# A change to a kernel

A Trainium2 kernel in raw Bass. Each change is traced through the code before it is run; then its result is given, and at the end why.

## The inputs

From the reference program:

~~~python
kernel_name = 'mk_flamingo_gated_d1_seqx_r8_8f1c74'
~~~

The reference program's inputs, by name, type and shape:

~~~text
x: float32 [64, 64, 128]
ctx_1024: float32 [64, 64, 128]
mask_BxS2_bk0: bool [64, 64]
g_xattn: float32 [1]
g_ffn: float32 [1]
L0_xattn_Wq: float32 [128, 1024]
L0_xattn_Wkv: float32 [128, 2048]
L0_xattn_Wout: float32 [1024, 128]
L0_xattn_bout: float32 [128]
L0_xattn_g_media: float32 [128]
L0_xattn_b_media: float32 [128]
L0_xattn_g_latent: float32 [128]
L0_xattn_b_latent: float32 [128]
L0_ffn_wqkv: float32 [2, 128, 1536]
L0_ffn_q_scale: float32 [2, 64]
L0_ffn_k_scale: float32 [2, 64]
L0_ffn_wo: float32 [2, 512, 128]
L0_ffn_ln_g: float32 [2, 128]
L0_ffn_ln_b: float32 [2, 128]
L0_ffn_w1: float32 [2, 128, 682]
L0_ffn_b1: float32 [2, 682]
L0_ffn_w2: float32 [2, 341, 128]
L0_ffn_b2: float32 [2, 128]
~~~

## The kernel

This version passes the check below. Parts that the changes do not touch are left out, as marked.

~~~python
import concourse.bass as bass
from concourse import mybir
from contextlib import ExitStack
fp32 = mybir.dt.float32
bf16 = mybir.dt.bfloat16
fp32r = mybir.dt.float32r
u8 = mybir.dt.uint8
ALU = mybir.AluOpType
ACT = mybir.ActivationFunctionType
AX = mybir.AxisListType
BATCH, SEQ, DIM = 64, 64, 128
P = 128
PAIRS = BATCH // 2
XH, DH = 16, 64
HPB = XH // 2
KEYS = 2 * SEQ
FH = 8
INNER = FH * DH
LAYERS = 2
HID = DIM * 4 * 2 // 3
HB = [(0, 128), (128, 128), (256, HID - 256)]
GROUP = 4
GROUPS = PAIRS // GROUP
EPS = 1e-5
# ... lines 25 to 30 stand in the diff
    if not isinstance(value, int) or value > 0:
        eng.wait_ge(sem, value)
def att_loop(eng, tile, base, n, lead_in):
    def need(sem, value, times=1):
        if not isinstance(value, int) or value > 0:
            eng.wait_ge(sem, base * times + value)
# ... lines 37 to 39 left out
    with eng.Fori(3, n // 2 - 1) as k:
# ... lines 41 to 45 left out
def mlp_need(eng, base, base3):
    def need(sem, value, triple=False):
        if not isinstance(value, int) or value > 0:
            eng.wait_ge(sem, (base3 if triple else base) + value)
# ... lines 50 to 58 left out
def moments(dve, stats, mean, var, tmp, n, sem, base):
    half = DIM // 2
    me, mo, ve_, vo = stats[:, 0:n, 1], stats[:, 0:n, 4], stats[:, 0:n, 2], stats[:, 0:n, 5]
    dve.tensor_tensor(tmp[:, 0:n], me, mo, ALU.subtract).then_inc(sem, 1)
    dve.wait_ge(sem, base + 1)
    dve.tensor_tensor(mean[:, 0:n], me, mo, ALU.add)
    dve.tensor_tensor(tmp[:, 0:n], tmp[:, 0:n], tmp[:, 0:n], ALU.mult)
    dve.tensor_tensor(var[:, 0:n], ve_, vo, ALU.add).then_inc(sem, 1)
    dve.wait_ge(sem, base + 2)
    dve.tensor_scalar(mean[:, 0:n], mean[:, 0:n], 0.5, None, ALU.mult)
    dve.tensor_scalar(tmp[:, 0:n], tmp[:, 0:n], 0.25, None, ALU.mult).then_inc(sem, 1)
    dve.wait_ge(sem, base + 3)
    dve.scalar_tensor_tensor(tmp[:, 0:n], var[:, 0:n], 1.0 / (2 * half), tmp[:, 0:n],
                             ALU.mult, ALU.add).then_inc(sem, 1)
    dve.wait_ge(sem, base + 4)
    dve.tensor_scalar(var[:, 0:n], tmp[:, 0:n], EPS, None, ALU.add).then_inc(sem, 1)
    dve.wait_ge(sem, base + 5)
def build(nc, x, ctx_t, mask, g_x, g_f, wq, wkv, wout, bout, g_media, b_media, g_latent, b_latent,
# ... lines 77 to 80 left out
    with stack:
        stack.enter_context(nc.allow_non_contiguous_dma(reason="parameters that lie one to a partition"))
        def sb(name, shape, dt=fp32):
            return stack.enter_context(nc.sbuf_tensor(name, shape, dt))
        def sem(name):
            return stack.enter_context(nc.semaphore(name))
        NB = 2 * pairs
        XC = sb("XC", [P, BATCH, DIM])
        X1 = sb("X1", [P, pairs, DIM])
        Y = XC[:, 0:pairs, :]
        XS = XC[:, PAIRS:BATCH, :].rearrange("p (k a) d -> p k (a d)", k=4)
        ident = sb("ident", [P, P])
        identb = sb("identb", [P, P], bf16)
        shift = sb("shift", [P, P])
        causal = sb("causal", [P, SEQ], bf16)
# ... lines 96 to 122 left out
        QP = sb("QP", [P, 2, 2, XH, SEQ])
        YT = sb("YT", [P, 2, XH, 2, SEQ])
        QPf = QP[:, :, :, :, :].rearrange("p a b h q -> p (a b h q)")
        YTf = YT[:, :, :, :, :].rearrange("p a h b q -> p (a h b q)")
        Wq = QPf[:, 0:XH * DH]
        Wkv = QPf[:, XH * DH:3 * XH * DH]
        Wout = QPf[:, 3 * XH * DH:4 * XH * DH].rearrange("p (c o) -> p c o", o=DIM)
        WT = YTf[:, 0:3 * XH * DH].rearrange("p (w c o) -> p w c o", w=3, o=DIM)
        mask_u8 = YTf[0:1, 3 * XH * DH:3 * XH * DH + NB * SEQ // 4].bitcast(u8).rearrange("p (b s) -> p b s", s=SEQ)
        Pr = sb("Pr", [P, 4, 4, KEYS])
        PTh = sb("PTh", [P, 2, 512], fp32r)
        PTl = sb("PTl", [P, 2, 512], fp32r)
# ... lines 135 to 143 stand in the diff
        W2 = sb("W2", [P, 3, DIM])
        b1a = sb("b1a", [P, 3])
        b1g = sb("b1g", [P, 3])
        b2t = sb("b2t", [P, DIM])
        lng = sb("lng", [P, 1])
        lnb = sb("lnb", [P, 1])
        rot = sb("rot", [P, 4, DH])
# ... lines 151 to 172 stand in the diff
        fr = sb("fr", [P, 2, 4, 2])
        PTf = YTf[:, 1024:1536].rearrange("p (c n) -> p c n", n=P)
        OTf = YTf[:, 2048:2560].rearrange("p (c n) -> p c n", n=P)
        ST2 = sb("ST2", [P, GROUP, 6])
        MV = sb("MV", [P, GROUP, 2])
        ve = sb("ve", [P, GROUP])
        rs = sb("rs", [P, GROUP])
# ... lines 180 to 186 left out
        banks = stack.enter_context(nc.psum_tensor("bank", [P, 8, 512], fp32))
        bank = [banks[:, i, :] for i in range(8)]
# ... lines 189 to 199 left out
        s_tanh, s_cb = sem("gates_ready"), sem("bf16_constants")
# ... lines 201 to 208 left out
        s_lw = sem("attention_weights_loaded")
# ... lines 210 to 212 left out
        s_ready = sem("layer_input_tiles")
        s_rt = sem("rotary_tables_built")
        s_bn = sem("row_statistics")
        s_ws = sem("attention_weights_split")
        s_w1 = sem("mlp_weights_split")
# ... lines 218 to 223 stand in the diff
            sp.dma_start(ident[:, :], ident_d).then_inc(s_id, 16)
            sp.dma_start(Wq[:, :], wq).then_inc(s_wq, 16)
            for i, r in enumerate((slice(0, FIRST), slice(FIRST, NB))):
                sp.dma_start(XC[0:SEQ, r, :], ctx_t[r].rearrange("b s d -> s b d")).then_inc(s_in[i], 16)
                sp.dma_start(XC[SEQ:P, r, :], x[r].rearrange("b s d -> s b d")).then_inc(s_in[i], 16)
                if i == 0:
                    sp.dma_start(Wkv[:, :], wkv).then_inc(s_wk, 16)
                    sp.dma_start(Wout[:, :, :], wout.rearrange("(c p) o -> p c o", p=P)).then_inc(s_wo_, 16)
            sp.dma_start(X1[:, :, :], x.rearrange("(t b) s d -> (b s) t d", b=2)).then_inc(s_xp, 16)
# ... lines 233 to 239 stand in the diff
            def load_mlp(lay):
                sp.dma_start(W1raw, w1[bass.ds(lay, 1)].rearrange("l p n -> (l p) n")).then_inc(s_mw, 16)
                w2l = w2[bass.ds(lay, 1)].rearrange("l k o -> (l k) o")
                b1l = b1[bass.ds(lay, 1), :].rearrange("l k -> k l")
                for j, (h0, hn_) in enumerate(HB):
                    sp.dma_start(W2[0:hn_, j, :], w2l[h0:h0 + hn_, :]).then_inc(s_mw, 16)
# ... lines 246 to 261 stand in the diff
                    sp.wait_ge(s_fin, g1)
                else:
                    sp.wait_ge(s_fin_last, 1)
                r = slice(g0 * GROUP, g1 * GROUP)
                sp.dma_start(out.rearrange("(t b) s d -> (b s) t d", b=2)[:, r, :], Y[:, r, :]).then_inc(s_out, 16)
            sp.wait_ge(s_out, 16 * len(stores))
# ... lines 268 to 275 left out
        s_st, s_ag, s_v1, s_r1 = sem("x_stats"), sem("x_aggr"), sem("x_var_eps"), sem("x_rstd")
        s_v2, s_r2, s_r3 = sem("x_var2"), sem("x_rstd2"), sem("x_rstd_product")
        s_KXh = sem("keys_high")
        s_KT, s_KTe, s_KX = sem("keys_transposed"), sem("keysT_in_sbuf"), sem("keys_copied")
# ... lines 280 to 294 stand in the diff
                  "nh": "m_high_part", "nl": "m_low_part"}
        M = {k: sem(v) for k, v in mnames.items()}
        @block.tensor
        def _(pe):
            pe.wait_ge(s_id, 16)
            pe.wait_ge(s_wq, 16)
            for g in range(6):
                if g == 2:
                    pe.wait_ge(s_wk, 16)
                for i in range(4):
                    blk = 4 * (g % 2) + i
                    src = Wq if g < 2 else Wkv
                    c = (blk + (HPB if g >= 4 else 0)) * P
                    last = nc.tensor.transpose(bank[g][:, i * P:(i + 1) * P], src[:, c:c + P], ident[:, :])
# ... lines 309 to 387 left out
            pe.wait_ge(s_cb, 2)
# ... lines 389 to 407 left out
            with pe.Fori(1, pairs // 2 - 2) as k:
                body(k * 2)
            body(pairs - 4)
            body(pairs - 2)
            body(pairs)
            def att_tile(need, t, p):
                q = 1 - p
# ... lines 415 to 440 stand in the diff
                    last.then_inc(A["wo"], 1)
                if valid(t - 1, pairs):
                    j = t - 1
                    need(A["ote"], j - 1)
                    need(A["sc"], j + 1)
                    for c in range(8):
# ... lines 447 to 452 stand in the diff
                    need(A["res"], j)
                    for c in range(4):
# ... lines 455 to 465 stand in the diff
                    need(A["sb"], j)
                    for e in range(2):
                        nc.tensor.matmul(bank[5 + e][:, 0:256].rearrange("p (c k) -> p c k", c=4), identb[:, :],
                                         causal[:, None, :].to_broadcast([P, 4, SEQ]),
                                         start=True, stop=False, skip_group_check=True)
                    for c in range(4):
                        for e in range(2):
                            for b in range(2):
                                r = slice(64 * e, 64 * e + 64)
                                last = nc.tensor.matmul(
                                    bank[5 + e][64 * b:64 * b + 64, c * SEQ:(c + 1) * SEQ],
                                    FT[r, c, 64 * b:64 * b + 64], FT[r, 4 + c, 64 * b:64 * b + 64],
                                    start=False, stop=(c == 3), skip_group_check=True)
                    last.then_inc(A["s"], 1)
                if valid(t - 2, pairs):
                    j = t - 2
# ... lines 482 to 495 stand in the diff
                    need(M["hc"], g + 1)
                    ytile = Y[:, bass.ds(g * GROUP, GROUP), :]
                    hb = bank[0][:, :].rearrange("p (t d) -> p t d", t=GROUP)
                    nc.tensor.matmul(hb[:, :, DIM // 2:], shift[:, :], ytile[:, :, DIM // 2:],
                                     start=True, stop=True).then_inc(M["h"], 1)
            def mlp_transposed(need, g):
                if valid(g, groups):
                    need(M["hn"], g + 1)
                    need(M["te"], g)
                    for k in range(GROUP):
                        last = nc.tensor.transpose(bank[1][:, k * P:(k + 1) * P], hn[:, k, :], ident[:, :])
                    last.then_inc(M["t"], 1)
            def mlp_group(need, g, p):
                if valid(g, groups):
                    need(M["nl"], g + 1)
                    for k, (h0, hw) in enumerate(HB):
# ... lines 512 to 534 left out
            with pe.Fori(0, LAYERS) as lay:
# ... lines 536 to 538 left out
                pe.wait_ge(s_lw, lay * (16 * LW) + 16 * LW)
                pe.wait_ge(s_ws, lay * 2 + 2)
# ... lines 541 to 554 left out
        def _(act):
            act.dma_start(mask_u8[:, :, :], mask[None, :, :]).then_inc(s_msk, 16)
            for dst, src in ((G[0:SEQ, :], g_media[None, :].to_broadcast([SEQ, DIM])),
                             (G[SEQ:P, :], g_latent[None, :].to_broadcast([SEQ, DIM])),
                             (Bt[0:SEQ, :], b_media[None, :].to_broadcast([SEQ, DIM])),
                             (Bt[SEQ:P, :], b_latent[None, :].to_broadcast([SEQ, DIM]))):
                act.dma_start(dst, src).then_inc(s_gb, 16)
# ... lines 562 to 568 stand in the diff
                             (yc[:, 0, 2:2 + LAYERS], ln_b.rearrange("l p -> p l"))):
                act.dma_start(dst, src).then_inc(s_ctab, 16)
            for g in (0, 2, 4):
                act.wait_ge(s_tr, g + 1)
                act.activation(WT[:, g // 2, 0:4, :], bank[g][:, :], ACT.Copy).then_inc(s_wta, 1)
            for g in (0, 2):
                act.wait_ge(s_pa, g + 1)
                act.activation(Am[:, g // 2:8:2, :], bank[g][:, :], ACT.Copy).then_inc(s_aa, 1)
            for g in (0, 2):
# ... lines 578 to 584 stand in the diff
                act.wait_ge(s_KT, t + 1)
                wait(act, s_S, 4 * (t - 1))
                wait(act, s_Q, 4 * (t - 1))
                kb = bank[KT_BANK][:, 0:2 * KEYS]
                act.activation(KT[:, par, :, :], kb, ACT.Copy).then_inc(s_KTe, 1)
            def queries_out(t, par, c):
                act.wait_ge(s_Q, 4 * t + c + 1)
                wait(act, s_S, 4 * (t - 1))
                src = bank[Q_BANK[c % 2]][:, :].rearrange("p (h b q) -> p b h q", h=4, b=2)
                act.activation(QP[:, par, :, 4 * c:4 * c + 4, :], src, ACT.Copy).then_inc(s_Qe, 1)
            def probsT_out(n, uu):
                act.wait_ge(s_PT, n + 1)
                wait(act, s_Y, n - 1)
                act.activation(PTh[:, uu % 2, :], bank[PT_BANK][:, :], ACT.Copy).then_inc(s_PTe, 1)
            def keys_high(t, par):
                act.wait_ge(s_KN, t + 1)
                wait(act, s_Y, 4 * (t - 1))
                act.activation(KXh[:, par, :, :], KN[:, par, :, :], ACT.Copy).then_inc(s_KXh, 1)
            def exps(n, uu):
                act.wait_ge(s_sub, n + 1)
                act.activation(Pr[:, uu, :, :], Pr[:, uu, :, :], ACT.Exp, scale=X_SCALE).then_inc(s_exp, 1)
            def mixed_out(t, par, uu):
# ... lines 607 to 609 left out
                src = bank[Y_BANK][:, :].rearrange("p (h q) -> p h q", q=SEQ)
                act.activation(YT[:, par, 8 * half:8 * half + 8, b, :], src, ACT.Copy).then_inc(s_Ye, 1)
# ... lines 612 to 633 left out
            body(0)
            with act.Fori(1, pairs // 2 - 2) as k:
                body(k * 2)
# ... lines 637 to 643 stand in the diff
                if valid(t - 2, pairs):
                    j = t - 2
                    need(A["sb"], j + 1)
                    act.activation(Pf[:, p, :, :, :], Pf[:, p, :, :, :], ACT.Exp, scale=F_SCALE).then_inc(A["e"], 1)
                if valid(t - 3, pairs):
# ... lines 649 to 661 stand in the diff
                if valid(t - 1, pairs):
# ... lines 663 to 701 stand in the diff
                    act.activation(bank[0][:, :].rearrange("p (t d) -> p t d", t=GROUP)[:, :, 0:DIM // 2],
                                   Y[:, bass.ds(g * GROUP, GROUP), 0:DIM // 2], ACT.Copy).then_inc(M["hc"], 1)
            def mlp_transposed_out(need, g):
                if valid(g, groups):
                    need(M["t"], g + 1)
                    need(M["nl"], g)
                    act.activation(nT[:, :], bank[1][:, :], ACT.Identity, bias=lnb[:, 0:1],
                                   scale=lng[:, 0:1]).then_inc(M["te"], 1)
            def mlp_group(need, g, p):
                if valid(g, groups):
                    for k, (h0, hw) in enumerate(HB):
# ... lines 713 to 719 left out
            def mlp_weights_high(lay):
                act.wait_ge(s_mw, lay * (16 * MW) + 16 * MW)
                act.activation(W1h[:, :], W1raw, ACT.Copy).then_inc(s_w1, 1)
            def layer(lay):
                need = mlp_need(act, lay * groups, lay * (3 * groups))
                def lead_in(att_need, late):
                    if late == -1:
                        mlp_weights_high(lay)
                    if late == 0:
                        att_need(A["res"], GROUP)
                        att_need(A["rot"], pairs)
# ... lines 731 to 736 left out
                att_loop(act, att_tile, lay * pairs, pairs, lead_in)
                mlp_loop(act, mlp_group, need, groups)
            with act.Fori(0, LAYERS) as lay:
# ... lines 740 to 745 stand in the diff
                dve.wait_ge(s_st, t + 1)
                dve.memset(scratch[:, 5:6], 0.0)
                for b in range(2):
# ... lines 749 to 751 left out
                dve.tensor_scalar(V1[:, par, :], MX[:, par, :, 1], EPS, None, ALU.add).then_inc(s_v1, 1)
            def second_variance(t, par):
                dve.wait_ge(s_r1, t + 1)
                dve.tensor_tensor(V2[:, par, :], R1[:, par, :], R1[:, par, :], ALU.mult).then_inc(s_v2, 1)
                dve.wait_ge(s_v2, 3 * t + 1)
                dve.tensor_tensor(V2[:, par, :], V2[:, par, :], MX[:, par, :, 1], ALU.mult).then_inc(s_v2, 1)
                dve.wait_ge(s_v2, 3 * t + 2)
                dve.tensor_scalar(V2[:, par, :], V2[:, par, :], EPS, None, ALU.add).then_inc(s_v2, 1)
            def latents_rstd(t, par):
                dve.wait_ge(s_r2, t + 1)
                dve.tensor_tensor(R1[SEQ:P, par, :], R1[SEQ:P, par, :], R2[SEQ:P, par, :],
                                  ALU.mult).then_inc(s_r3, 1)
# ... lines 764 to 771 left out
            def softmax_first(n, uu):
                dve.wait_ge(s_S, n + 1)
                sv = bank[S_BANK[uu % 2]][:, :].rearrange("p (h k) -> p h k", h=4)
                dve.tensor_reduce(mx[:, uu, :], sv, AX.X, ALU.max).then_inc(s_max, 1)
                dve.wait_ge(s_max, n + 1)
                wait(dve, s_PT, n - 3)
                dve.tensor_tensor(Pr[:, uu, :, :], sv, mx[:, uu, :, None].to_broadcast([P, 4, KEYS]),
                                  ALU.subtract).then_inc(s_sub, 1)
            def softmax_second(n, uu):
                dve.wait_ge(s_exp, n + 1)
                dve.tensor_reduce(sm[:, uu, :], Pr[:, uu, :, :], AX.X, ALU.add).then_inc(s_sum, 1)
                dve.wait_ge(s_sum, n + 1)
                dve.reciprocal(rc[:, uu, :], sm[:, uu, :]).then_inc(s_rec, 1)
            def add_cross(t):
# ... lines 786 to 788 left out
                dve.scalar_tensor_tensor(x1, bank[OUT_BANK][:, 0:DIM], tg[:, 0:1], x1,
                                         ALU.mult, ALU.add).then_inc(s_xa, 1)
            def x1_stats(t):
                dve.wait_ge(s_xa, t + 1)
                dve.memset(scratch[:, 5:6], 0.0)
                dve.bn_stats(ST1[:, :], X1[:, bass.ds(t, 1), :]).then_inc(s_bn, 1)
# ... lines 795 to 798 left out
                dve.tensor_scalar(VX1[:, :], MX1[:, 1:2], EPS, None, ALU.add).then_inc(s_xv, 1)
            def x1_normalise(t):
                dve.wait_ge(s_xr, t + 1)
                dve.tensor_scalar(Y[:, bass.ds(t, 1), :].rearrange("p o d -> p (o d)"),
                                  X1[:, bass.ds(t, 1), :].rearrange("p o d -> p (o d)"),
                                  MX1[:, 0:1], RX1[:, :], ALU.subtract, ALU.mult).then_inc(s_ready, 1)
            def probsT_split(n, uu):
                dve.wait_ge(s_PTe, n + 1)
                wait(dve, s_Y, n - 1)
                dve.tensor_tensor(PTl[:, uu % 2, :], bank[PT_BANK][:, :], PTh[:, uu % 2, :].bitcast(fp32),
                                  ALU.subtract).then_inc(s_PTl, 1)
# ... lines 810 to 831 left out
            dve.tensor_scalar(bout_t[:, :], bout_t[:, :], tg[:, 0:1], None, ALU.mult).then_inc(s_set, 1)
# ... lines 833 to 865 left out
            with dve.Fori(2, pairs // 2 - 2) as k:
                body(k * 2)
            body(pairs - 4)
            body(pairs - 2)
            body(pairs)
# ... lines 871 to 876 stand in the diff
                    j = t - 2
                    need(A["e"], j + 1)
                    dve.tensor_reduce(fs[:, p, :, :], Pf[:, p, :, :, :], AX.X, ALU.add).then_inc(A["su"], 1)
                    need(A["su"], j + 1)
                    dve.reciprocal(fr[:, p, :, :], fs[:, p, :, :]).then_inc(A["r"], 1)
# ... lines 882 to 904 stand in the diff
                    dve.tensor_tensor(hTl[:, q, :], bank[2][:, 0:P], hTh[:, q, :].bitcast(fp32),
                                      ALU.subtract).then_inc(A["hl"], 1)
                if valid(t - 1, pairs):
                    j = t - 1
                    need(A["s"], j + 1)
                    need(A["pt"], j - 1)
                    sv = banks[:, 5:7, 0:256].rearrange("p e (c k) -> p e c k", c=4)
                    dve.tensor_reduce(fm[:, q, :, :].rearrange("p c e -> p e c"), sv, AX.X, ALU.max).then_inc(A["m"], 1)
                    need(A["m"], j + 1)
                    dve.tensor_tensor(Pf[:, q, :, :, :].rearrange("p c e k -> p e c k"), sv,
                                      fm[:, q, :, :].rearrange("p c e -> p e c")[:, :, :, None]
                                      .to_broadcast([P, 2, 4, SEQ]), ALU.subtract).then_inc(A["sb"], 1)
            def mlp_stats(need, g):
                if valid(g, groups):
                    need(M["h"], g + 1)
                    hb = bank[0][:, :].rearrange("p (t d) -> p t d", t=GROUP)
                    for k in range(GROUP):
# ... lines 922 to 929 left out
                    dve.tensor_scalar(ve[:, :], MV[:, :, 1], EPS, None, ALU.add).then_inc(M["ve"], 1)
# ... lines 931 to 939 left out
            def mlp_split(need, g):
                if valid(g, groups):
# ... lines 942 to 945 left out
                    dve.tensor_tensor(nTl[:, :], nT[:, :], nTh[:, :].bitcast(fp32),
                                      ALU.subtract).then_inc(M["nl"], 1)
            def mlp_group(need, g, p):
                mlp_normed(need, g + 1)
                if valid(g, groups):
                    for k, (h0, hw) in enumerate(HB):
                        need(M["g"], 3 * g + k + 1, True)
                        need(M["d"], g - 1)
                        dve.scalar_tensor_tensor(u[0:hw, p, k, :], bank[2 + k][0:hw, :], b1a[0:hw, k:k + 1],
                                                 ge[0:hw, k, :], ALU.add, ALU.mult).then_inc(M["u"], 1)
                mlp_split(need, g + 1)
                mlp_stats(need, g + 2)
                if valid(g - 1, groups):
# ... lines 959 to 961 left out
                    dve.tensor_tensor(y, bank[3][:, :].rearrange("p (t d) -> p t d", t=GROUP), y,
                                      ALU.add).then_inc(M["res"], 1)
                if valid(g - 1, groups):
# ... lines 965 to 967 left out
                    dve.tensor_tensor(y, y, b2t[:, None, :].to_broadcast([P, GROUP, DIM]), ALU.add).then_inc(s_ready, GROUP)
            with dve.Fori(0, LAYERS) as lay:
# ... lines 970 to 973 left out
                def lead_in(att_need, late):
                    if late == -pairs:
                        dve.wait_ge(s_lw, lay * (16 * LW) + 16 * LW)
# ... lines 977 to 982 left out
                        dve.wait_ge(s_pm, 2)
# ... lines 984 to 986 left out
                        dve.tensor_copy(lnb[:, :], lnp[:, bass.ds(lay + LAYERS, 1)]).then_inc(s_rt, 1)
# ... lines 988 to 995 left out
                dve.wait_ge(A["res"], li + pairs)
# ... lines 997 to 1000 left out
            dve.wait_ge(s_ready, (LAYERS + 1) * pairs)
            r = slice(pairs - GROUP, pairs)
            dve.scalar_tensor_tensor(Y[:, r, :], Y[:, r, :], tg[:, 1:2], X1[:, r, :],
# ... lines 1004 to 1010 stand in the diff
                pool.wait_ge(s_v1, t + 1)
                pool.tensor_tensor(R1[:, par, :], V1[:, par, :], mhb[:, 0:2], ALU.pow).then_inc(s_r1, 1)
            def rows_rstd2(t, par):
                pool.wait_ge(s_v2, 3 * t + 3)
                pool.tensor_tensor(R2[:, par, :], V2[:, par, :], mhb[:, 0:2], ALU.pow).then_inc(s_r2, 1)
            def scale_keys(t, par):
# ... lines 1017 to 1019 left out
                pool.tensor_tensor(KN[:, par, :, :], XN[:, par, :, :], G[:, None, :].to_broadcast([P, 2, DIM]),
                                   ALU.mult).then_inc(s_KG, 1)
                pool.wait_ge(s_KG, t + 1)
                pool.tensor_tensor(KN[:, par, :, :], KN[:, par, :, :], Bt[:, None, :].to_broadcast([P, 2, DIM]),
                                   ALU.add).then_inc(s_KN, 1)
            def keys_low(t, par):
                pool.wait_ge(s_KXh, t + 1)
                pool.tensor_tensor(KXl[:, par, :, :], KN[:, par, :, :], KXh[:, par, :, :].bitcast(fp32),
                                   ALU.subtract).then_inc(s_KX, 1)
            def add_bias(t):
                x1 = X1[:, bass.ds(t, 1), :].rearrange("p o d -> p (o d)")
                pool.tensor_tensor(x1, x1, bout_t[:, :], ALU.add).then_inc(s_xb, 1)
            def x1_rstd(t):
                pool.wait_ge(s_xv, t + 1)
# ... lines 1034 to 1040 stand in the diff
            pool.wait_ge(s_msk, 16)
            pool.tensor_scalar(mask_row[:, :, :], mask_u8[:, :, :], NEG, 0.0, ALU.mult, ALU.add).then_inc(s_mr, 1)
            rows_rstd(0, 0)
            rows_rstd(1, 1)
# ... lines 1045 to 1051 left out
            pool.tensor_copy(lnp[:, :], yc[:, 0, 0:2 * LAYERS]).then_inc(s_pm, 1)
            rows_rstd2(2, 0)
            def body(t0):
                for dt in range(2):
                    t = t0 + dt
                    par = dt
                    for uu in range(4):
# ... lines 1059 to 1069 left out
                        if valid(t, pairs):
                            pool.wait_ge(s_rec, n + 1)
                            pool.tensor_tensor(Pr[:, uu, :, :], Pr[:, uu, :, :],
                                               rc[:, uu, :, None].to_broadcast([P, 4, KEYS]), ALU.mult).then_inc(s_pn, 1)
# ... lines 1074 to 1084 left out
            def att_tile(need, t, p):
                q = 1 - p
                if valid(t - 2, pairs):
                    j = t - 2
                    need(A["r"], j + 1)
                    pool.tensor_tensor(Pf[:, p, :, :, :], Pf[:, p, :, :, :],
                                       fr[:, p, :, :, None].to_broadcast([P, 4, 2, SEQ]), ALU.mult).then_inc(A["pn"], 1)
                if valid(t, pairs):
                    need(A["rot"], t + 1)
                    need(A["f"], t - 1)
                    for o, s_ in ((0, 32), (32, 0)):
                        last = pool.tensor_tensor(qr[p][:, :, :, o:o + 32], rab[p][:, :, 0, :, o:o + 32],
                                                  rab[p][:, :, 1, :, s_:s_ + 32], ALU.add)
                    last.then_inc(A["ad"], 1)
                    need(A["y0"], t + 1)
                    pool.tensor_tensor(rt[:, :], rn[:, p, :], rn[:, p, :], ALU.mult).then_inc(A["nw"], 1)
# ... lines 1101 to 1107 stand in the diff
                    need(A["ad"], t + 1)
                    x = qr[p][:, :, :, :].rearrange("p w h d -> p (w h) d")
                    pool.tensor_tensor(x, x, rn[:, p, :, None].to_broadcast([P, 2 * FH, DH]),
                                       ALU.mult).then_inc(A["sc"], 1)
            def mlp_rstd(need, g):
                if valid(g, groups):
                    need(M["ve"], g + 1)
                    pool.tensor_tensor(rs[:, :], ve[:, :], mhb[:, 0:GROUP], ALU.pow).then_inc(M["rs"], 1)
            def mlp_group(need, g, p):
                mlp_rstd(need, g + 2)
            def last_group(need, g, p):
                mlp_rstd(need, g + 2)
                if valid(g - 2, groups):
                    r = bass.ds((g - 2) * GROUP, GROUP)
                    pool.wait_ge(s_ready, (g - 1) * GROUP + LAYERS * pairs)
                    pool.tensor_tensor(scratch[:, 7:8], mhb[:, 0:1], mhb[:, 0:1], ALU.add)
                    pool.tensor_tensor(Y[:, r, :], Y[:, r, :], tg[:, None, 1:2].to_broadcast([P, GROUP, DIM]),
                                       ALU.mult).then_inc(s_gated, 1)
                    pool.wait_ge(s_gated, (g - 2) + 1)
                    pool.tensor_tensor(Y[:, r, :], Y[:, r, :], X1[:, r, :], ALU.add).then_inc(s_fin, 1)
# ... lines 1128 to 1134 left out
                att_loop(pool, att_tile, lay * pairs, pairs, lead_in)
                mlp_rstd(need, 1)
                mlp_loop(pool, group, need, groups)
            with pool.Fori(0, LAYERS - 1) as lay:
# ... lines 1139 to 1145 stand in the diff
    import numpy as np
    ident = np.eye(P, dtype=np.float32)
    shift = np.zeros((P, P), np.float32)
    for o in range(P):
        if o % SEQ:
            shift[o - 1, o] = 1.0
    q = np.arange(P)[:, None] % SEQ
    causal = np.where(q < np.arange(SEQ)[None, :], np.float32(NEG), np.float32(0.0)).astype(np.float32)
    half = np.arange(0, DH, 2, dtype=np.float32)
    freqs = np.arange(SEQ, dtype=np.float32)[:, None] * (1.0 / 10000.0 ** (half / DH)).astype(np.float32)[None, :]
    freqs = np.concatenate([freqs, freqs], -1)
    base = (half + 0.4 * DH) / (1.4 * DH)
    power = (np.arange(SEQ, dtype=np.float32) - SEQ // 2) / 32.0
    scale = base[None, :] ** power[:, None]
    scale = np.concatenate([scale, scale], -1)
    cos, sin = np.cos(freqs), np.sin(freqs)
    sign = np.where(np.arange(DH) < DH // 2, -1.0, 1.0)[None, :]
    rot = np.stack([cos * scale, cos / scale, sign * sin * scale, sign * sin / scale], 1).astype(np.float32)
# ... lines 1164 to 1184 left out
~~~

## The check

Each version is built for the chip and then run in the instruction-level simulator with its race detector on. The run must end, and the outputs must be finite and agree with the reference within bounds. A version can fail by a data race, a semaphore race, a deadlock, NaN or inf, wrong values, a read of memory that it has not written, or a refusal by the build. The simulator fills memory that was never written with NaN and refuses most reads of bytes that still belong to an earlier tile.

## Change 1, to the kernel above

~~~diff
--- before.py
+++ after.py
@@ -25,6 +25,8 @@
 NEG = -1e30
 X_SCALE = DH ** -0.5
 F_SCALE = 8.0
+NEWTON_SCALE = 2.0 ** (2.0 / 3.0)
+NEWTON_CONST = 1.5 * 2.0 ** (1.0 / 3.0)
 def valid(i, n):
     return not isinstance(i, int) or 0 <= i < n
 def wait(eng, sem, value):
@@ -135,9 +137,9 @@
         mx = sb("mx", [P, 4, 4])
         sm = sb("sm", [P, 4, 4])
         rc = sb("rc", [P, 4, 4])
-        Wqkv = sb("Wv", [P, INNER])
-        Wh = sb("Wh", [P, 2 * INNER], fp32r)
-        Wl = sb("Wl", [P, 2 * INNER], fp32r)
+        Wvraw = sb("Wv", [P, INNER])
+        Wh = sb("Wh", [P, 3 * INNER], fp32r)
+        Wl = sb("Wl", [P, 3 * INNER], fp32r)
         Wo = sb("Wo", [P, FH // 2, DIM])
         W1h = sb("W1h", [P, 2 * HID], fp32r)
         W1l = sb("W1l", [P, 2 * HID], fp32r)
@@ -151,22 +153,23 @@
         qks = sb("qks", [P, 2, DH])
         RT = sb("RT", [P, 2, 2, DH])
         yc = sb("yc", [P, 2, DIM])
-        hT = sb("hT", [P, 2, P])
         hTh = sb("hTh", [P, 2, P], fp32r)
         hTl = sb("hTl", [P, 2, P], fp32r)
         sq = XS[:, 0, :].rearrange("p (h d) -> p h d", d=DH)
+        ssc = sb("ssc", [P, 2, 16, 2])
         ss = sb("ss", [P, 2, 16])
         rl = sb("rl", [P, 16])
         rn = sb("rn", [P, 2, 16])
         rt = sb("rt", [P, 16])
-        c15 = sb("c15", [P, 16])
+        cn = sb("cn", [P, 16])
         rab = [XS[:, 2:4, :].rearrange("p a n -> p (a n)").rearrange("p (w j h d) -> p w j h d", w=2, j=2, d=DH),
                QPf[:, 2048:4096].rearrange("p (w j h d) -> p w j h d", w=2, j=2, d=DH)]
         qr = [XS[:, 1, :].rearrange("p (w h d) -> p w h d", w=2, d=DH),
               sb("qr", [P, 2, FH, DH])]
         Wraw = XS[:, 1, :]
         FT = YTf[:, 0:1024].rearrange("p (c n) -> p c n", n=P)
-        V = sb("V", [P, 2, 2, 4, DH])
+        V = sb("V", [P, 2, FH, DH])
+        VX = sb("VX", [P, 2, 4, DH])
         Pf = sb("Pf", [P, 2, 4, 2, SEQ])
         fm = sb("fm", [P, 2, 4, 2])
         fs = sb("fs", [P, 2, 4, 2])
@@ -218,6 +221,15 @@
         s_pm = sem("pool_constants")
         s_XN = sem("tokens_normalised")
         LW, MW = 5, 11
+        label = {"yc": "copied", "h": "hT_psum", "he": "hT_sbuf", "hl": "hT_low_part", "qk": "qk_psum",
+                 "sqd": "q_squares", "sqk": "k_squares", "ssd": "norms2", "cl": "norms2_clipped",
+                 "ln": "norms2_log", "y0": "inv_norms_first", "nw": "inv_norms_steps", "rotk": "k_cos_and_sin_parts",
+                 "rot": "q_cos_and_sin_parts", "ad": "qk_rotated", "sc": "qk_scaled",
+                 "v": "v_psum", "ve": "v_sbuf", "vx": "v_other_half", "f": "qkT_psum", "fe": "qkT_sbuf",
+                 "s": "f_scores", "m": "f_max", "sb": "f_shifted", "e": "f_exp", "su": "f_sum",
+                 "r": "f_rec", "pn": "f_probs", "pt": "f_probsT_psum", "pte": "f_probsT_sbuf",
+                 "o": "f_outT_psum", "ote": "f_outT_sbuf", "wo": "f_proj", "res": "f_residual"}
+        A = {k: sem(v) for k, v in label.items()}
         RAW_FREE = 3 * PAIRS // 4
         @block.sync
         def _(sp):
@@ -233,7 +245,7 @@
             def load_attention(lay):
                 wl = wqkv[bass.ds(lay, 1)].rearrange("l p n -> (l p) n")
                 sp.dma_start(Wraw, wl[:, 0:2 * INNER]).then_inc(s_lw, 16)
-                sp.dma_start(Wqkv[:, :], wl[:, 2 * INNER:]).then_inc(s_lw, 16)
+                sp.dma_start(Wvraw[:, :], wl[:, 2 * INNER:]).then_inc(s_lw, 16)
                 sp.dma_start(Wo[:, :, :], wo[bass.ds(lay, 1)].rearrange("l (c p) o -> p (l c) o", p=P)).then_inc(s_lw, 16)
                 sp.dma_start(qks[:, 0, :], q_scale[bass.ds(lay, 1), :].to_broadcast([P, DH])).then_inc(s_lw, 16)
                 sp.dma_start(qks[:, 1, :], k_scale[bass.ds(lay, 1), :].to_broadcast([P, DH])).then_inc(s_lw, 16)
@@ -246,16 +258,51 @@
                     sp.dma_start(b1a[0:hn_, j:j + 1], b1l[h0:h0 + hn_, :]).then_inc(s_mw, 16)
                     sp.dma_start(b1g[0:hn_, j:j + 1], b1l[HID + h0:HID + h0 + hn_, :]).then_inc(s_mw, 16)
                 sp.dma_start(b2t[:, :], b2[bass.ds(lay, 1), :].to_broadcast([P, DIM])).then_inc(s_mw, 16)
+            def shifted_tile(base, t, p):
+                sp.wait_ge(s_pm, 2)
+                if not isinstance(t, int) or t >= 2:
+                    sp.wait_ge(A["h"], base + t - 1)
+                y = Y[:, bass.ds(t, 1), :].rearrange("p o d -> p (o d)")
+                sp.dma_start(yc[:, p, 0:64], y[:, 0:64]).then_inc(A["yc"], 16)
+                sp.dma_start(yc[1:64, p, 64:P], y[0:63, 64:P]).then_inc(A["yc"], 16)
+                sp.dma_start(yc[65:P, p, 64:P], y[64:127, 64:P]).then_inc(A["yc"], 16)
+            def crossed_values(base, t, p):
+                sp.wait_ge(A["ve"], base + t + 1)
+                for e in range(2):
+                    src = V[64 - 64 * e:P - 64 * e, p, :, :].rearrange("p (c e) d -> p c e d", e=2)[:, :, e, :]
+                    sp.dma_start(VX[64 * e:64 * e + 64, p, :, :], src).then_inc(A["vx"], 16)
+            def first_shifted_tiles(base):
+                sp.wait_ge(s_ready, base + GROUP)
+                shifted_tile(base, 0, 0)
+                shifted_tile(base, 1, 1)
+            def moved_tiles(base):
+                sp.wait_ge(s_ready, base + pairs)
+                shifted_tile(base, 2, 0)
+                shifted_tile(base, 3, 1)
+                for t in range(2):
+                    crossed_values(base, t, t)
+                    shifted_tile(base, t + 4, t)
+                with sp.Fori(1, pairs // 2 - 2) as k:
+                    for dt in range(2):
+                        crossed_values(base, k * 2 + dt, dt)
+                        shifted_tile(base, k * 2 + (4 + dt), dt)
+                for t in range(pairs - 4, pairs):
+                    crossed_values(base, t, t % 2)
             sp.wait_ge(s_XN, min(RAW_FREE, pairs))
             load_attention(0)
+            sp.wait_ge(s_pm, 2)
+            first_shifted_tiles(0)
             sp.wait_ge(s_A, 1)
             load_mlp(0)
+            moved_tiles(0)
             with sp.Fori(1, LAYERS) as lay:
                 sp.wait_ge(s_A, lay * 1 + 1)
                 load_attention(lay)
+                first_shifted_tiles(lay * pairs)
                 sp.wait_ge(s_M, lay * 1 + 1)
                 sp.wait_ge(s_ready, lay * pairs + pairs)
                 load_mlp(lay)
+                moved_tiles(lay * pairs)
             stores = [(g, g + 2) for g in range(0, groups - 2, 2)] + [(groups - 2, groups - 1), (groups - 1, groups)]
             for g0, g1 in stores:
                 if g1 < groups:
@@ -280,15 +327,6 @@
         s_OUT, s_xa, s_x1 = sem("cross_out"), sem("cross_out_added"), sem("x1_ready")
         S_BANK, Q_BANK, PT_BANK, Y_BANK, OUT_BANK, KT_BANK = (0, 1), (2, 3), 4, 5, 6, 7
         STEPS = 4 * pairs
-        label = {"yc": "copied", "h": "hT_psum", "he": "hT_sbuf", "hl": "hT_low_part", "qk": "qk_psum",
-                 "sqd": "q_squares", "sqk": "k_squares", "ssd": "norms2", "cl": "norms2_clipped",
-                 "ln": "norms2_log", "y0": "inv_norms_first", "nw": "inv_norms_steps", "rotk": "k_cos_and_sin_parts",
-                 "rot": "q_cos_and_sin_parts", "ad": "qk_rotated", "sc": "qk_scaled",
-                 "v": "v_psum", "ve": "v_sbuf", "f": "qkT_psum", "fe": "qkT_sbuf",
-                 "s": "f_scores", "m": "f_max", "sb": "f_shifted", "e": "f_exp", "su": "f_sum",
-                 "r": "f_rec", "pn": "f_probs", "pt": "f_probsT_psum", "pte": "f_probsT_sbuf",
-                 "o": "f_outT_psum", "ote": "f_outT_sbuf", "wo": "f_proj", "res": "f_residual"}
-        A = {k: sem(v) for k, v in label.items()}
         mnames = {"hc": "m_unshifted", "h": "m_shifted", "bs": "m_stats", "ba": "m_aggr", "ve": "m_var_eps", "rs": "m_rstd",
                   "hn": "m_normed", "t": "m_normedT", "te": "m_normedT_sbuf", "a": "m_up", "g": "m_gelu",
                   "u": "m_gated", "d": "m_down", "res": "m_residual",
@@ -415,26 +453,15 @@
                 if valid(t, pairs):
                     need(A["hl"], t + 1)
                     need(A["rot"], t)
+                    need(A["sqk"], t)
                     for w in range(2):
                         for k, (l, r) in enumerate(((hTh, Wh), (hTh, Wl), (hTl, Wh))):
                             last = nc.tensor.matmul(bank[w][:, :], l[:, p, :], r[:, w * 512:(w + 1) * 512],
                                                     start=(k == 0), stop=(k == 2))
                     last.then_inc(A["qk"], 1)
-                if valid(t - 1, pairs):
-                    j = t - 1
-                    need(A["hl"], j + 1)
-                    wv = Wqkv[:, :].rearrange("p (c e d) -> p c e d", e=2, d=DH)
-                    nc.tensor.matmul(bank[2][:, 0:8], identb[:, :], identb[:, 0:8], start=True, stop=True)
-                    for b in range(2):
-                        for e in range(2):
-                            last = nc.tensor.matmul(
-                                bank[2][64 * e:64 * e + 64, b * 256:(b + 1) * 256].rearrange("p (c d) -> p c d", d=DH),
-                                hT[:, q, 64 * b:64 * b + 64], wv[:, :, e, :], start=True, stop=True)
-                    last.then_inc(A["v"], 1)
                 if valid(t - 3, pairs):
                     j = t - 3
                     need(A["ote"], j + 1)
-                    need(A["pte"], j + 1)
                     for c in range(4):
                         last = nc.tensor.matmul(bank[7][:, 0:DIM], OTf[:, c, :], Wo[:, c, :],
                                                 start=(c == 0), stop=(c == 3))
@@ -447,6 +474,13 @@
                         last = nc.tensor.transpose(bank[3 + c // 4][:, (c % 4) * P:(c % 4 + 1) * P],
                                                    qr[q][:, c // 4, 2 * (c % 4):2 * (c % 4) + 2, :], ident[:, :])
                     last.then_inc(A["f"], 1)
+                if valid(t - 1, pairs):
+                    j = t - 1
+                    need(A["hl"], j + 1)
+                    for k, (l, r) in enumerate(((hTh, Wh), (hTh, Wl), (hTl, Wh))):
+                        last = nc.tensor.matmul(bank[2][:, :], l[:, q, :], r[:, 2 * INNER:],
+                                                start=(k == 0), stop=(k == 2))
+                    last.then_inc(A["v"], 1)
                 if valid(t - 2, pairs):
                     j = t - 2
                     need(A["pn"], j + 1)
@@ -455,11 +489,9 @@
                         last = nc.tensor.transpose(bank[7][:, c * P:(c + 1) * P], Pf[:, p, c, :, :], ident[:, :])
                     last.then_inc(A["pt"], 1)
                 if valid(t + 1, pairs):
-                    need(A["yc"], t + 2)
+                    need(A["yc"], 48 * (t + 2), 48)
                     need(A["ve"], t)
-                    nc.tensor.matmul(bank[2][0:64, 0:P], yc[:, q, 0:64], ident[:, :], start=True, stop=True)
-                    nc.tensor.matmul(bank[2][64:P, 0:P], yc[:, q, 64:P], shift[:, :],
-                                     start=True, stop=True).then_inc(A["h"], 1)
+                    nc.tensor.transpose(bank[2][:, 0:P], yc[:, q, :], ident[:, :]).then_inc(A["h"], 1)
                 if valid(t - 1, pairs):
                     j = t - 1
                     need(A["fe"], j + 1)
@@ -482,14 +514,16 @@
                     need(A["pte"], j + 1)
                     need(A["fe"], min(j + 2, pairs) if isinstance(j, int) else j + 2)
                     need(A["ve"], j + 1)
+                    need(A["vx"], 32 * (j + 1), 32)
                     nc.tensor.matmul(bank[3][:, 0:8], identb[:, :], identb[:, 0:8], start=True, stop=True)
                     for c in range(4):
                         for b in range(2):
                             for e in range(2):
                                 r = slice(64 * e, 64 * e + 64)
+                                v = V[r, p, 2 * c + e, :] if b == e else VX[r, p, c, :]
                                 last = nc.tensor.matmul(
-                                    bank[3 + e][r, c * P + 64 * b:c * P + 64 * b + 64],
-                                    V[r, p, b, c, :], PTf[r, c, 64 * b:64 * b + 64], start=True, stop=True)
+                                    bank[3][r, c * P + 64 * b:c * P + 64 * b + 64],
+                                    v, PTf[r, c, 64 * b:64 * b + 64], start=True, stop=True)
                     last.then_inc(A["o"], 1)
             def mlp_shifted(need, g):
                 if valid(g, groups):
@@ -562,7 +596,7 @@
             for dst, src in ((bout_t[:, :], bout[None, :].to_broadcast([P, DIM])),
                              (gates[:, 0:1], g_x[None, :].to_broadcast([P, 1])),
                              (gates[:, 1:2], g_f[None, :].to_broadcast([P, 1])),
-                             (hT[:, 0, 0:SEQ], causal_d),
+                             (qr[1][:, 0, 0, :], causal_d),
                              (shift[:, :], shift_d),
                              (rot[:, :, :], rot_d),
                              (yc[:, 0, 0:LAYERS], ln_g.rearrange("l p -> p l")),
@@ -578,7 +612,7 @@
                 act.wait_ge(s_pb, g + 1)
                 act.activation(Bm[:, g // 2:8:2, :], bank[4 + g][:, :], ACT.Copy).then_inc(s_ba, 1)
             act.wait_ge(s_ctab, 16 * N_CONST)
-            act.activation(causal[:, :], hT[:, 0, 0:SEQ], ACT.Copy).then_inc(s_cb, 1)
+            act.activation(causal[:, :], qr[1][:, 0, 0, :], ACT.Copy).then_inc(s_cb, 1)
             act.activation(identb[:, :], ident[:, :], ACT.Copy).then_inc(s_cb, 1)
             act.activation(tg[:, :], gates[:, :], ACT.Tanh).then_inc(s_tanh, 1)
             def keysT_out(t, par):
@@ -637,7 +671,8 @@
             body(pairs - 4)
             body(pairs - 2)
             act.wait_ge(s_lw, 16 * LW)
-            act.activation(Wh[:, :], Wraw, ACT.Copy).then_inc(s_ws, 1)
+            act.activation(Wh[:, 0:2 * INNER], Wraw, ACT.Copy)
+            act.activation(Wh[:, 2 * INNER:], Wvraw[:, :], ACT.Copy).then_inc(s_ws, 1)
             body(pairs)
             def att_tile(need, t, p):
                 q = 1 - p
@@ -649,13 +684,17 @@
                     j = t - 3
                     need(A["o"], j + 1)
                     need(A["wo"], j)
-                    act.activation(OTf[0:64, :, :], bank[3][0:64, :], ACT.Copy)
+                    act.activation(OTf[:, :, :], bank[3][:, :], ACT.Copy).then_inc(A["ote"], 1)
                 if valid(t, pairs):
                     need(A["qk"], t + 1)
                     need(A["ssd"], t)
                     act.activation(sq[:, 0:8, :], bank[0][:, :], ACT.Square).then_inc(A["sqd"], 1)
-                if valid(t - 3, pairs):
-                    act.activation(OTf[64:P, :, :], bank[4][64:P, :], ACT.Copy).then_inc(A["ote"], 1)
+                if valid(t - 1, pairs):
+                    j = t - 1
+                    need(A["f"], j + 1)
+                    need(A["s"], j)
+                    act.activation(FT[:, :, :], banks[:, 3:5, :].rearrange("p a n -> p (a n)"),
+                                   ACT.Copy).then_inc(A["fe"], 1)
                 if valid(t, pairs):
                     need(A["rotk"], t + 1)
                     act.activation(sq[:, 8:16, :], bank[1][:, :], ACT.Square).then_inc(A["sqk"], 1)
@@ -663,39 +702,23 @@
                     j = t - 1
                     need(A["v"], j + 1)
                     need(A["o"], j - 1)
-                    act.activation(V[:, q, :, :, :], bank[2][:, :], ACT.Copy).then_inc(A["ve"], 1)
-                if valid(t - 1, pairs):
-                    j = t - 1
-                    need(A["f"], j + 1)
-                    need(A["s"], j)
-                    act.activation(FT[:, :, :], banks[:, 3:5, :].rearrange("p a n -> p (a n)"),
-                                   ACT.Copy).then_inc(A["fe"], 1)
-                if valid(t, pairs):
-                    need(A["cl"], t + 1)
-                    need(A["y0"], t)
-                    act.activation(rl[:, :], ss[:, p, :], ACT.Ln, scale=-2.0).then_inc(A["ln"], 1)
+                    act.activation(V[:, q, :, :], bank[2][:, :], ACT.Copy).then_inc(A["ve"], 1)
                 if valid(t - 2, pairs):
                     j = t - 2
                     need(A["pt"], j + 1)
                     need(A["o"], j)
                     act.activation(PTf[:, :, :], bank[7][:, :], ACT.Copy).then_inc(A["pte"], 1)
+                if valid(t + 1, pairs):
+                    need(A["h"], t + 2)
+                    need(A["v"], t)
+                    act.activation(hTh[:, q, :], bank[2][:, 0:P], ACT.Copy).then_inc(A["he"], 1)
                 if valid(t, pairs):
+                    need(A["cl"], t + 1)
+                    need(A["y0"], t)
+                    act.activation(rl[:, :], ss[:, p, :], ACT.Ln, scale=NEWTON_SCALE).then_inc(A["ln"], 1)
                     need(A["ln"], t + 1)
                     need(A["sc"], t - 1)
                     act.activation(rn[:, p, :], rl[:, :], ACT.Exp, scale=-0.5).then_inc(A["y0"], 1)
-                if valid(t + 1, pairs):
-                    need(A["h"], t + 2)
-                    need(A["v"], t)
-                    act.activation(hTh[:, q, :], bank[2][:, 0:P], ACT.Copy)
-                    act.activation(hT[:, q, :], bank[2][:, 0:P], ACT.Copy).then_inc(A["he"], 1)
-                if valid(t + 2, pairs):
-                    if isinstance(t, int) and t == -2:
-                        need(s_ready, 1)
-                    if isinstance(t, int) and t == -1:
-                        need(s_ready, pairs)
-                    need(A["h"], t + 1)
-                    act.activation(yc[:, p, :], Y[:, bass.ds(t + 2, 1), :].rearrange("p o d -> p (o d)"),
-                                   ACT.Copy).then_inc(A["yc"], 1)
             def mlp_unshifted(need, g):
                 if valid(g, groups):
                     need(M["hn"], g)
@@ -740,6 +763,8 @@
                 layer(lay)
         @block.vector
         def _(dve):
+            dve.memset(yc[0:1, :, 64:P], 0.0)
+            dve.memset(yc[64:65, :, 64:P], 0.0)
             def row_stats(t, par):
                 dve.bn_stats(ST[:, par, 0, :], XC[:, bass.ds(2 * t, 1), :])
                 dve.bn_stats(ST[:, par, 1, :], XC[:, bass.ds(2 * t + 1, 1), :]).then_inc(s_st, 1)
@@ -871,6 +896,10 @@
             body(pairs + 2)
             dve.wait_ge(s_xa, pairs)
             dve.memset(scratch[:, 1:2], 0.0).then_inc(s_A, 1)
+            def rotated(w, p):
+                src = bank[w][:, :].rearrange("p (h d) -> p h d", d=DH)
+                return dve.tensor_tensor(rab[p][:, w, :, :, :], src[:, None, :, :].to_broadcast([P, 2, FH, DH]),
+                                         RT[:, w, :, None, :].to_broadcast([P, 2, FH, DH]), ALU.mult)
             def att_tile(need, t, p):
                 q = 1 - p
                 if valid(t - 2, pairs):
@@ -882,23 +911,20 @@
                 if valid(t, pairs):
                     need(A["qk"], t + 1)
                     need(A["ad"], t - 1)
-                    for w, signal in ((1, A["rotk"]), (0, A["rot"])):
-                        if w == 0:
-                            need(A["sqd"], t + 1)
-                        src = bank[w][:, :].rearrange("p (h d) -> p h d", d=DH)
-                        dve.tensor_tensor(rab[p][:, w, :, :, :],
-                                          src[:, None, :, :].to_broadcast([P, 2, FH, DH]),
-                                          RT[:, w, :, None, :].to_broadcast([P, 2, FH, DH]), ALU.mult).then_inc(signal, 1)
-                    need(A["sqk"], t + 1)
-                    need(A["sc"], t - 1)
-                    dve.tensor_reduce(ss[:, p, :], sq[:, :, :], AX.X, ALU.add).then_inc(A["ssd"], 1)
-                    need(A["ssd"], t + 1)
-                    dve.tensor_scalar(ss[:, p, :], ss[:, p, :], 1e-24, -0.5, ALU.max, ALU.mult).then_inc(A["cl"], 1)
+                    rotated(1, p).then_inc(A["rotk"], 1)
                 if valid(t - 3, pairs):
                     j = t - 3
                     need(A["wo"], j + 1)
                     y = Y[:, bass.ds(t - 3, 1), :].rearrange("p o d -> p (o d)")
                     dve.tensor_tensor(y, bank[7][:, 0:DIM], y, ALU.add).then_inc(A["res"], 1)
+                if valid(t, pairs):
+                    need(A["sqd"], t + 1)
+                    rotated(0, p).then_inc(A["rot"], 1)
+                    need(A["sqk"], t + 1)
+                    need(A["sc"], t - 1)
+                    dve.tensor_reduce(ssc[:, p, :, 0], sq[:, :, :], AX.X, ALU.add).then_inc(A["ssd"], 1)
+                    need(A["ssd"], t + 1)
+                    dve.tensor_reduce(ss[:, p, :], ssc[:, p, :, :], AX.X, ALU.max).then_inc(A["cl"], 1)
                 if valid(t + 1, pairs):
                     need(A["he"], t + 2)
                     need(A["qk"], t)
@@ -1004,7 +1030,8 @@
                                      ALU.mult, ALU.add).then_inc(s_fin_last, 1)
         @block.gpsimd
         def _(pool):
-            pool.memset(c15[:, :], 1.5)
+            pool.memset(cn[:, :], NEWTON_CONST)
+            pool.memset(ssc[:, :, :, 1], 1e-24)
             pool.memset(mhb[:, :], -0.5).then_inc(s_pm, 1)
             pool.wait_ge(s_pm, 1)
             def rows_rstd(t, par):
@@ -1034,7 +1061,9 @@
                 pool.tensor_tensor(RX1[:, :], VX1[:, :], mhb[:, 0:1], ALU.pow).then_inc(s_xr, 1)
             def attention_weights_low(lay):
                 pool.wait_ge(s_ws, lay * 2 + 1)
-                pool.tensor_tensor(Wl[:, :], Wraw, Wh[:, :].bitcast(fp32), ALU.subtract).then_inc(s_ws, 1)
+                pool.tensor_tensor(Wl[:, 0:2 * INNER], Wraw, Wh[:, 0:2 * INNER].bitcast(fp32), ALU.subtract)
+                pool.tensor_tensor(Wl[:, 2 * INNER:], Wvraw[:, :], Wh[:, 2 * INNER:].bitcast(fp32),
+                                   ALU.subtract).then_inc(s_ws, 1)
             def mlp_weights_low(lay):
                 pool.wait_ge(s_w1, lay * 2 + 1)
                 pool.tensor_tensor(W1l[:, :], W1raw, W1h[:, :].bitcast(fp32), ALU.subtract).then_inc(s_w1, 1)
@@ -1101,7 +1130,7 @@
                     need(A["nw"], 4 * t + 1, 4)
                     pool.tensor_tensor(rt[:, :], rt[:, :], ss[:, p, :], ALU.mult).then_inc(A["nw"], 1)
                     need(A["nw"], 4 * t + 2, 4)
-                    pool.tensor_tensor(rt[:, :], rt[:, :], c15[:, :], ALU.add).then_inc(A["nw"], 1)
+                    pool.tensor_tensor(rt[:, :], cn[:, :], rt[:, :], ALU.subtract).then_inc(A["nw"], 1)
                     need(A["nw"], 4 * t + 3, 4)
                     pool.tensor_tensor(rn[:, p, :], rn[:, p, :], rt[:, :], ALU.mult).then_inc(A["nw"], 1)
                     need(A["nw"], 4 * t + 4, 4)
@@ -1139,7 +1168,8 @@
                 layer(lay, mlp_group)
                 pool.wait_ge(s_lw, lay * (16 * LW) + 32 * LW)
                 pool.tensor_tensor(scratch[:, 4:5], mhb[:, 0:1], mhb[:, 0:1], ALU.add)
-                pool.tensor_copy(Wh[:, :], Wraw).then_inc(s_ws, 1)
+                pool.tensor_copy(Wh[:, 0:2 * INNER], Wraw)
+                pool.tensor_copy(Wh[:, 2 * INNER:], Wvraw[:, :]).then_inc(s_ws, 1)
                 attention_weights_low(lay + 1)
             layer(LAYERS - 1, last_group)
 def tables():
~~~

### Trace

1. The hunks in order.
- Constants NEWTON_SCALE and NEWTON_CONST are added.
- `Wqkv` becomes `Wvraw`, and `Wh`/`Wl` widen to 3*INNER.
- `hT` goes, `ssc` arrives, and `c15` becomes `cn`. `V` becomes [P,2,8,64], and `VX` is new.
- The `A` table moves up and gains "vx".
- SP gains `shifted_tile` (three DMAs, yc +48), `crossed_values` (two DMAs, vx +32) and their driver loops.
- PE: qk also waits sqk. The v matmuls become three split passes into bank 2, issued after f. wo loses its pte wait. h becomes one transpose. o writes only bank 3 and reads V or VX.
- ACT: causal is staged through `qr[1]`. The `Wh` split, OTf, FT, V, hTh and Ln/Exp are reordered, and the yc copy goes.
- DVE: yc row memsets, `rotated`, the residual between the two rotations, and `ss` by a max reduce.
- Pool: memsets, the low weight part in two pieces, a subtract in Newton, and a `Wh` copy in two pieces.

2. Newton step. With n the squared norm, y0 = (2^(2/3)·n)^(-1/2) = w·2^(-1/3). The product is y0·(1.5·2^(1/3) − y0²n) = w(1.5 − 0.5w²n), the intended step. `tensor_tensor(rt, cn, rt, subtract)` has the right sign.

3. Clipping. `ssc[..., 0]` holds the sum and `ssc[..., 1]` holds 1e-24 from the Pool memset. That memset precedes the mhb memset on the same in-order queue, the latter increments s_pm, and DVE waits `s_pm` 2. The second reduce waits ssd t+1. The overwrite of `ss[p]` follows `need(A["sc"], t - 1)`, which covers Pool's reads for tile t-2.

4. Token shift. Rows 1..63 receive y rows 0..62, and rows 65..127 receive 64..126. Rows 0 and 64 of columns 64: are DVE zeros, which no DMA touches. The ln tables occupy columns 0..3 of slot 0; Pool copies them before s_pm 2, and SP waits `s_pm, 2`. The memset reaches PE through DVE's s_ready, SP and yc. The transpose then gives the same matrix as the old pair of matmuls.

5. Reuse of yc. Tile t overwrites tile t-2 after `sp.wait_ge(A["h"], base + t - 1)`, so h of tiles 0..t-2 is done. The data slots are protected. Layer 1 begins after s_ready 36, past all of layer 0's attention.

6. Head layout. PTf rows 64e.. hold keys of head 2c+e. For b == e, `V[r, p, 2c+e]` is batch b's tokens. For b != e, VX rows 64e.. come from V rows 64-64e.., head parity e. Shapes are [64,4,64] on both sides. The values agree.

7. V and VX reuse. ACT writes V(j) after o count j-1, covering tile j-2; that o waited for its vx, so the DMA read of V is done as well. VX(j) starts after ve j+1, which follows that same o. Closed.

8. Bank 2. v(t-1) waits hl for tile t-1; h(t) was already read by ACT and DVE, because the trip's earlier `need(A["hl"], t + 1)` covers it. h(t+1) waits ve t. hTh[q] is overwritten only after v count t, so v(t-1) has read it.

9. Banks 3 and 7. f(t-1) waits ote for tiles through t-3, so OTf's read of bank 3 is over. o(t-2) waits fe for tile t-1. wo(t-3) lost pte, but PE waited pte j+1 before o(j) one trip earlier. pt(t-2) waits res for tiles through t-3.

10. Does o now break the row-tile rule? e=0 reads rows 0..63 and writes partitions 0..63 of bank 3; e=1 uses 64..127 for both. The Trainium skill's PSUM page measures the error for different row tiles in one bank and quadrant; these quadrants differ, although its quoted guide warns about different row tiles in one bank more broadly. This remains a smaller suspicion for a bank conflict.

11. Deadlock. SP's order is yc(0), yc(1), load_mlp, yc(2), yc(3), then crossed(t) and yc(t+4). PE needs vx(t) in trip t+2, after ve(t) in trip t+1. h(t+3) needs yc(t+3), issued after crossed(t-1). The loop k=1..13 covers tiles 2..27 and shifts up to 31; the tail covers 28..31. On ACT, FT precedes sqk and V, and f precedes v on PE. No cycle appears.

12. Space. Wh and Wl add 4 KiB, VX 2 KiB, ssc 256 B, and hT frees 1 KiB. The full total cannot be formed. The large printed buffers (32+16+16+16+8+8 KiB and the weights) leave room.

13. Semaphore yc. PE at t=-1 runs `need(A["yc"], 48 * (t + 2), 48)`, a wait for 48. Which increments can meet it? SP issues `shifted_tile(base, 0, 0)` and then `shifted_tile(base, 1, 1)`. For t < 2 the only wait is s_pm, already met. Six DMAs, worth 96, are in flight on one semaphore. Tile 1's engine completions can supply part of the 48 while tile 0's third DMA is still landing. Does queue order close this? The Trainium skill's DMA page says completion is not FIFO per issuing engine, and says that two in-flight DMAs sharing one semaphore let a wait pass before the first has fully landed. No line closes it.

14. A middle trip: yc(t+4) is issued after h count t+3, so tiles t+3 and t+4 can be in flight together while PE waits for 48(t+4). The race recurs there. vx has the same shape: crossed(1) is issued once ve reaches 2, which needs only v(1), issued in trip 2 before o(0) waits `32 * (j + 1)` = 32. Four DMAs may then share that wait.

15. The printed older DMA waits mostly take a full total: s_lw 16·LW, s_ctab 16·N_CONST, s_mw 16·MW, and s_in split in two semaphores. The new partial thresholds depart from that pattern.

16. Weighing. Arithmetic, layout, slot reuse and order of trips hold. The first fault met is the wait for yc 48 with 96 outstanding, then vx; both are waits that different increments can meet. The bank 3 sharing in step 10 ranks below. The forecast is a semaphore race, with a pass remaining possible if the detector treats one queue's DMAs as ordered.

Verdict before the run: it fails with a semaphore race (chance of passing: 27 in 100).

### Result

The version failed with a semaphore race.

~~~text
SemaphoreRace: PE (I-1552) waits for semaphore $139 copied >= 48, which can be met by SP (I-70) (incremented it to 16), SP (I-71) (incremented it to 32), SP (I-72) (incremented it to 48) and also by SP (I-74) (incremented it to 64), SP (I-75) (incremented it to 80), SP (I-76) (incremented it to 96): on hardware the wait may pass after either.
~~~

## Trying a fix

Steps 13 and 14 found it: PE's wait `copied >= 48` can be met by tile 0's I-70, I-71, I-72 or tile 1's I-74, I-75, I-76. Each slot needs its own semaphore, counted per slot; `vx` has the same slip and is mended alike.

~~~diff
--- before.py
+++ after.py
@@ -231,4 +231,6 @@
                  "o": "f_outT_psum", "ote": "f_outT_sbuf", "wo": "f_proj", "res": "f_residual"}
         A = {k: sem(v) for k, v in label.items()}
+        s_yc = (A["yc"], sem("copied_odd"))
+        s_vx = (A["vx"], sem("v_other_half_odd"))
         RAW_FREE = 3 * PAIRS // 4
         @block.sync
@@ -264,12 +266,12 @@
                     sp.wait_ge(A["h"], base + t - 1)
                 y = Y[:, bass.ds(t, 1), :].rearrange("p o d -> p (o d)")
-                sp.dma_start(yc[:, p, 0:64], y[:, 0:64]).then_inc(A["yc"], 16)
-                sp.dma_start(yc[1:64, p, 64:P], y[0:63, 64:P]).then_inc(A["yc"], 16)
-                sp.dma_start(yc[65:P, p, 64:P], y[64:127, 64:P]).then_inc(A["yc"], 16)
+                sp.dma_start(yc[:, p, 0:64], y[:, 0:64]).then_inc(s_yc[p], 16)
+                sp.dma_start(yc[1:64, p, 64:P], y[0:63, 64:P]).then_inc(s_yc[p], 16)
+                sp.dma_start(yc[65:P, p, 64:P], y[64:127, 64:P]).then_inc(s_yc[p], 16)
             def crossed_values(base, t, p):
                 sp.wait_ge(A["ve"], base + t + 1)
                 for e in range(2):
                     src = V[64 - 64 * e:P - 64 * e, p, :, :].rearrange("p (c e) d -> p c e d", e=2)[:, :, e, :]
-                    sp.dma_start(VX[64 * e:64 * e + 64, p, :, :], src).then_inc(A["vx"], 16)
+                    sp.dma_start(VX[64 * e:64 * e + 64, p, :, :], src).then_inc(s_vx[p], 16)
             def first_shifted_tiles(base):
                 sp.wait_ge(s_ready, base + GROUP)
@@ -490,5 +492,5 @@
                     last.then_inc(A["pt"], 1)
                 if valid(t + 1, pairs):
-                    need(A["yc"], 48 * (t + 2), 48)
+                    need(s_yc[q], 24 * (t + (3 - q)), 24)
                     need(A["ve"], t)
                     nc.tensor.transpose(bank[2][:, 0:P], yc[:, q, :], ident[:, :]).then_inc(A["h"], 1)
@@ -515,5 +517,5 @@
                     need(A["fe"], min(j + 2, pairs) if isinstance(j, int) else j + 2)
                     need(A["ve"], j + 1)
-                    need(A["vx"], 32 * (j + 1), 32)
+                    need(s_vx[p], 16 * (j + (2 - p)), 16)
                     nc.tensor.matmul(bank[3][:, 0:8], identb[:, :], identb[:, 0:8], start=True, stop=True)
                     for c in range(4):
~~~

Tile t+2 reaches a slot's `yc` semaphore only after h of tile t, whose wait counted tile t; `vx` is closed through o and `ve`. The waits become 48, 96 and on per `yc` slot, 32, 64 per `vx` slot, with 768 and 512 a layer. The risks are left-out lines, two more semaphores, and a fault the first one hid, such as bank 3 or values. They leave a pass more likely. Chance of passing: 77 in 100.

The patched version passed the check.

The pass confirms that one semaphore per slot closes the `copied` race, and that the counts agree with the increments across both layers; the patched version was not run on a chip. It cures the fault and adds no wait: both slots may still be in flight. No part of the change is given up; the price is two semaphores. The `vx` half was mended in the same patch, and no run tested it alone.

## Why change 1 failed

The Trainium skill's DMA page gives the rule: completion is not FIFO per issuing engine, so each slot in flight needs its own semaphore, awaited at the full total issued on it. Before the change ACT made this copy with increments of 1, in queue order, and PE read `V` directly, so no DMA completion stood behind either wait. A chip would be harmed too: PE could transpose a partly landed `yc` slot.

The trace in hindsight. Steps 13 and 14 decided it, and both hold by the code. The run confirmed the `yc` race at its first wait, which also answers step 16's doubt for this wait: the detector does not treat the increments of these two tiles' DMAs on `copied` as ordered, although they share one queue. The message does not name the `vx` race of step 14, as the run did not get to it; by the code it was real, and the patched version removes it. Step 7's word "Closed" was too much for the change as run: it takes o's wait on `vx` as proof that the DMA read of `V` is done, and by step 14 that wait could pass early. In the same way step 5 shows that `h` has read the slot, but not that every DMA into it had landed. One semaphore per slot closes both. Step 10's doubt about bank 3 stays in the patched version: the simulator accepted it, which settles nothing for the chip. Step 12 rested on a space total that cannot be formed; the patched version has the same buffers and built.

To carry over. When an engine's in-order copy becomes several DMAs for double-buffered slots, check at each wait whether the next tile's DMAs can already be in flight on the same semaphore. If their increments are ordered neither after the wait nor after the increments that it counts, a partial threshold does not prove that the earlier tile has landed.
